# A change to a kernel

A Trainium2 kernel in raw Bass. Each change is traced through the code before it is run; then its result is given, and at the end why.

## The inputs

From the reference program:

~~~python
kernel_name = 'mk_adj_resnorm_d4_adj_64_10cda7'
~~~

The reference program's inputs, by name, type and shape:

~~~text
x: float32 [4096, 64]
adj: float32 [4096, 4096]
L0_gnn_weight: float32 [4, 64, 64]
L1_gnn_W_gat: float32 [64, 64]
L1_gnn_a_gat: float32 [128, 1]
L1_gnn_w_ih_e: float32 [192, 128]
L1_gnn_w_hh_e: float32 [192, 64]
L1_gnn_b_ih_e: float32 [192]
L1_gnn_b_hh_e: float32 [192]
L1_gnn_w_ih_n: float32 [192, 64]
L1_gnn_w_hh_n: float32 [192, 64]
L1_gnn_b_ih_n: float32 [192]
L1_gnn_b_hh_n: float32 [192]
L2_gnn_weight: float32 [64, 64]
L2_gnn_bias: float32 [64]
L3_gnn_weight: float32 [64, 64]
L3_gnn_bias: float32 [64]
~~~

## The kernel

This version passes the check below. Parts that the changes do not touch are left out, as marked.

~~~python
from contextlib import ExitStack
import numpy as np
import concourse.bass as bass
from concourse import mybir
ALU = mybir.AluOpType
ACT = mybir.ActivationFunctionType
AX_X = mybir.AxisListType.X
F32 = mybir.dt.float32
BF16 = mybir.dt.bfloat16
I16 = mybir.dt.int16
U8 = mybir.dt.uint8
P = 128
N = 4096
F = 64
NB = N // P
QC = 1024
NQ = N // QC
GB = 4
NS = NB // GB
HALF = 512
CB = QC // P
RING = 4
SLOTS = NQ * NS
# ... lines 24 to 29 left out
TINY_Q = 2.0 ** -63
MIN_NORM = 1e-15
TANH_CLIP = 1.0 - 1e-5
def adjacency_stack(nc, adjT, x, xT, cheb_w, gatWT, gat_a2, wieT, wheT, bie, bhe, winT, whnT, bin_, bhn,
                    w2, b2, w3, b3, out, upto=9):
    adj_slots = adjT.rearrange("(g k p) (q c) -> p g k q c", k=GB, p=P, c=QC)
    codes_dram = nc.dram_tensor("codes", [SLOTS, P, GB * QC], U8, kind="Internal").ap()
    ctx = ExitStack()
    with ctx:
        def sb(name, shape, dt=F32):
            return ctx.enter_context(nc.sbuf_tensor(name, shape, dt))
        def sem(name):
            return ctx.enter_context(nc.semaphore(name))
        ps = ctx.enter_context(nc.psum_tensor("ps", [P, 8, HALF], F32))
        WORK = 26 * 1024
        ring = sb("ring", [P, RING, GB, QC])
        X = sb("X", [P, NB, F])
        Y = sb("Y", [P, NB, F])
# ... lines 48 to 55 left out
        stats = sb("stats", [P, 10, NB])
        work = sb("work", [P, WORK])
        ident = sb("ident", [P, P])
# ... lines 59 to 77 left out
        b2_sb = sb("b2_sb", [P, F])
        b3_sb = sb("b3_sb", [P, F])
        fold = sb("fold", [P, F])
        minus_two = sb("minus_two", [P, 1])
        at = [0]
        def carve(words, reset=None):
            if reset is not None:
                at[0] = reset
            a = at[0]
            at[0] += words
            assert at[0] <= WORK, at[0]
            return work[:, a:a + words]
        T1 = carve(NB * F, 0).rearrange("p (b f) -> p b f", f=F)
# ... lines 91 to 104 left out
        parts = carve(NB * 3 * F // 2).bitcast(BF16).rearrange("p (b n) -> p b n", n=3 * F)
# ... lines 106 to 108 left out
        own = carve(GB * P).rearrange("p (k c) -> p k c", k=GB)
        gate = carve(CB * 2 * F).rearrange("p (c g f) -> p c g f", c=CB, g=2)
        small = carve(16 * 2 * CB).rearrange("p (i c n) -> p i c n", i=16, c=CB)
        code_in = carve(4 * QC, 0).bitcast(U8).rearrange("p (r k c) -> p r k c", r=4, k=GB)
# ... lines 113 to 119 stand in the diff
        near = carve(4 * QC).rearrange("p (u c) -> p u c", u=4)
# ... lines 121 to 128 stand in the diff
        mirror_f = turn_in[:].rearrange("p (h c) -> p h c", h=2)
        split_rest = [Y[:], support]
# ... lines 131 to 154 left out
        def round_unit(J, u):
# ... lines 156 to 158 left out
            I = ((J + 1) % NQ if off else J)
# ... lines 160 to 206 left out
        product_ready = [sem(f"product_ready{p}") for p in range(3)]
        product_copied = [sem(f"product_copied{p}") for p in range(3)]
        turned = [sem(f"turned{p}") for p in range(3)]
        turn_read = [sem(f"turn_read{p}") for p in range(3)]
        counts_ready = sem("counts_ready")
        counts_copied = sem("counts_copied")
        counts_turned = sem("counts_turned")
        counts_read = sem("counts_read")
        turn_steps = [sem(f"turn_steps{p}") for p in range(3)]
        norm_steps = [sem(f"norm_steps{l}") for l in range(4)]
        norm_root = [sem(f"norm_root{l}") for l in range(4)]
        normed = [sem(f"normed{l}") for l in range(4)]
        out_stored = sem("out_stored")
        row_steps = sem("row_steps")
        row_ready = sem("row_ready")
# ... lines 222 to 230 stand in the diff
        negs_made = sem("negs_made")
        signs_made = sem("signs_made")
        rect_ready = sem("rect_ready")
        pair_used = sem("pair_used")
        sums_copied = sem("sums_copied")
        x_q_ready = sem("x_q_ready")
# ... lines 237 to 244 left out
        layer1_sum = sem("layer1_sum")
# ... lines 246 to 252 left out
        support_read = sem("support_read")
# ... lines 254 to 263 stand in the diff
        dist_ready = sem("dist_ready")
# ... lines 265 to 278 left out
        agg_added = sem("agg_added")
        plus_made = sem("plus_made")
        agg_turned = sem("agg_turned")
        agg_read = sem("agg_read")
        tail_steps = sem("tail_steps")
        tail_act = sem("tail_act")
        moveT_ready = sem("moveT_ready")
        moveT_copied = sem("moveT_copied")
        moved_ready = sem("moved_ready")
        N_PUTS = 19
        G_SCORES = 10
# ... lines 290 to 297 stand in the diff
# ... lines 298 to 303 left out
        def _(sp):
# ... lines 305 to 324 left out
            with sp.Fori(1, NQ) as q:
                for s in range(NS):
                    wait_then_load(0, q, s, ring_used, q * NS + (s - RING + 1))
            for p in (1, 2):
                with sp.Fori(0, NQ) as q:
                    for s in range(NS):
                        wait_then_load(p, q, s, ring_used, q * NS + (p * SLOTS + s - RING + 1))
            if upto < 1:
                return
            for s in range(NS):
                if s < RING:
                    wait_then_load(3, 0, s, ring_used, 3 * SLOTS + s - RING + 1)
                else:
                    wait_then_load(3, 0, s, pair_used, 2 + 2 * (s - RING + 1))
            with sp.Fori(1, NQ) as q:
                for s in range(NS):
                    wait_then_load(3, q, s, pair_used, q * (2 * NS) + (2 + 2 * (s - RING + 1)))
            if upto < 2:
# ... lines 343 to 349 stand in the diff
                sp.dma_start(code_in[:, r].rearrange("p k c -> p (k c)"), src).then_inc(code_loaded[r], 16)
            for s in range(NS):
                if s >= RING:
                    sp.wait_ge(decay_dve, s - RING + 1)
                    sp.wait_ge(decay_act, s - RING + 1)
                load_codes(0, s)
            with sp.Fori(1, NQ) as q:
                for s in range(NS):
                    sp.wait_ge(decay_dve, q * NS + (s - RING + 1))
                    sp.wait_ge(decay_act, q * NS + (s - RING + 1))
                    sp.sem_inc(load_turns, 1)
                    load_codes(q, s)
            if upto < 3:
                return
            def load_pair(J, I, r):
                rows, cols = (J, I) if r < 2 else (I, J)
                src = adj_slots[:, bass.ds(rows * 2 + r % 2, 1), :, bass.ds(cols, 1), :].rearrange(
                    "p a k b c -> p (a k) (b c)")
                sp.dma_start(ring[:, r], src).then_inc(loaded[r], 16)
            for r in (0, 1):
                sp.wait_ge(pair_used, 2 + 2 * (SLOTS - RING + r + 1))
# ... lines 371 to 399 left out
        def _(pool):
            steps = [0]
            def step(ins):
                steps[0] += 1
                ins.then_inc(pool_steps, 1)
                pool.wait_ge(pool_steps, steps[0])
# ... lines 406 to 428 left out
            def stage(p, src, done):
                def work(q, first):
                    for s in range(NS):
# ... lines 432 to 435 left out
                        nc.gpsimd.tensor_copy(stage_f[:, s % 2, :, 0:F],
                                              src[:, bass.ds(g * GB, GB), :]).then_inc(done, 1)
                quarters(pool, work)
            pool.wait_ge(x_in, 32)
            stage(0, X, staged[0])
            pool.wait_ge(turn_read[0], NQ + 1)
            stage(1, T1, staged[1])
            pool.wait_ge(turn_read[1], NQ + 1)
# ... lines 444 to 450 stand in the diff
                nc.gpsimd.tensor_copy(x_q, X[:, bass.ds((n - 1) * CB, CB), :]).then_inc(x_q_ready, 1)
# ... lines 452 to 457 stand in the diff
                    nc.gpsimd.tensor_copy(stage_f[:, s % 2, :, 0:F],
                                          X[:, bass.ds(g * GB, GB), :]).then_inc(staged_parts[0], 1)
                    nc.gpsimd.tensor_copy(stage_b[:, s % 2], parts[:, bass.ds(g * GB, GB), :]).then_inc(
                        staged_parts[0], 1)
                    if s == 1 and not first:
                        stage_x(q)
# ... lines 464 to 472 stand in the diff
                    nc.gpsimd.tensor_copy(stage_b[:, s % 2], parts[:, s * GB:(s + 1) * GB, :]).then_inc(
                        staged_parts[1], 1)
# ... lines 475 to 481 stand in the diff
# ... lines 482 to 514 left out
        def _(pe):
# ... lines 516 to 562 left out
            for p in range(3):
                def work(q, first):
                    for s in range(NS):
# ... lines 566 to 573 left out
                        for i in range(GB):
# ... lines 575 to 588 left out
                            mm = nc.tensor.matmul(ps[F:2 * F, h, :], stage_f[:, t, kb, 0:F], ring[:, r, kb, cols],
                                                  start=start, stop=stop)
                        mm.then_inc(ring_used, 1)
                        if s == 1 and not first:
                            turn(p, q)
                quarters(pe, work, lambda: turn(p, NQ))
            if upto < 1:
                return
            pe.sem_inc(pair_used, 2)
            pe.wait_ge(turn_read[2], NQ + 1)
            pe.wait_ge(rows_read, NQ)
            def project(n):
                pe.wait_ge(x_q_ready, n)
                pe.wait_ge(sums_copied, n * 4)
                pe.sem_inc(turn_turns, 1)
# ... lines 604 to 620 left out
            def work(q, first):
                for s in range(NS):
                    r, t = s % RING, s % 2
                    pe.wait_ge(staged_parts[0], q * (2 * NS) + 2 * (s + 1))
                    for pair in range(2):
# ... lines 626 to 628 left out
                        for i in range(2):
# ... lines 630 to 632 left out
                            for h in range(2):
# ... lines 634 to 638 left out
                                for m in range(3):
# ... lines 640 to 642 left out
                                    mm = nc.tensor.matmul(ps[F:P, 2 + h, :], part, less[:, pair, i, cols],
                                                          start=start and m == 0, stop=stop and m == 2)
                        mm.then_inc(pair_used, 1)
                    if s == 1 and not first:
                        project(q)
# ... lines 648 to 663 stand in the diff
                                          start=True, stop=True)
                mm.then_inc(support_ready, 1)
            pe.wait_ge(support_read, NQ)
# ... lines 667 to 673 left out
            def work(q, first):
                for s in range(NS):
# ... lines 676 to 686 left out
                    for k in (0, 2):
                        for h in range(2):
                            for i in range(2):
                                w = decay[:, t, k + i, h * HALF:(h + 1) * HALF].bitcast(BF16)
                                mm = nc.tensor.matmul(ps[i * F:(i + 1) * F, h, :], stage_b[:, t, k + i, 2 * F:3 * F], w,
                                                      start=False, stop=s == NS - 1 and k == 2)
                    mm.then_inc(decay_used, 1)
                    if s == 1 and not first:
                        fold_sums(q)
# ... lines 696 to 713 stand in the diff
# ... lines 714 to 716 left out
                mm.then_inc(mirrored, 1)
# ... lines 718 to 723 left out
            def unit_step(at):
# ... lines 725 to 764 left out
                if v and v.off:
# ... lines 766 to 773 left out
# ... lines 774 to 809 stand in the diff
            def put(dst, src):
                act.dma_start(dst, src).then_inc(consts_in, 16)
            act.dma_start(X[:], x).then_inc(x_in, 16)
# ... lines 813 to 848 left out
            with act.Fori(1, NQ + 1) as n:
                act.wait_ge(ring_used, n * NS + SLOTS)
                act.wait_ge(counts_turned, n)
                nc.scalar.activation(count_in, ps[0:F, 6:8, :], ACT.Copy).then_inc(counts_copied, 1)
                copy_product(act, 1, n)
            with act.Fori(1, NQ + 1) as n:
                copy_product(act, 2, n)
# ... lines 856 to 862 stand in the diff
                act.wait_ge(att_ready, (n - 1) * CB + 1)
                nc.scalar.activation(turn_in[:, HALF:QC], ps[:, 3, :], ACT.Copy).then_inc(sums_copied, 1)
                nc.scalar.activation(weighted_in[:, HALF:QC], ps[:, 1, :], ACT.Copy).then_inc(sums_copied, 1)
# ... lines 866 to 902 left out
            def settle():
                copy_sums(NQ)
                copy_hidden(NQ)
                for i in range(3):
                    gate_part(NQ, i)
            quarters(act, sign_work, settle)
# ... lines 909 to 925 stand in the diff
                nc.scalar.activation(turn_in[:, HALF:QC], ps[:, 1, :], ACT.Copy).then_inc(sum2_copied, 1)
            def decay_work(q, first):
                for s in range(NS):
# ... lines 929 to 931 left out
                    nc.scalar.activation(decay[:, s % 2, 3, :], code_in[:, s % RING, 3, :], ACT.Copy,
                                         scale=128.0).then_inc(decay_act, 1)
                    if s == 0 and not first:
                        copy_sums2(q)
            quarters(act, decay_work, lambda: copy_sums2(NQ))
# ... lines 937 to 948 stand in the diff
                                     scale=minus_two[0:F + 2, :]).then_inc(staged_stat, 1)
            def unit_step(at):
                v = at(1)
# ... lines 952 to 980 left out
            for n in range(NQ):
# ... lines 982 to 992 stand in the diff
        def _(dve):
            V = nc.vector
            def steps_on(s, base=0):
                n = [0]
                def step(ins):
                    n[0] += 1
# ... lines 999 to 1017 stand in the diff
                V.tensor_copy(turn_w[:, p, 0:F], fold[:])
            V.tensor_tensor(w_first[:], cheb_sb[0:F, 0, :], cheb_sb[0:F, 2, :], ALU.subtract)
            V.tensor_tensor(turn_w[:, 0, F:P], cheb_sb[:, 1, :], cheb_sb[:, 3, :], ALU.subtract)
# ... lines 1021 to 1048 left out
            def read_turned(p, n):
# ... lines 1050 to 1059 left out
                if p == 1:
                    dve.wait_ge(counts_turned, n + 1)
                    V.tensor_copy(degrees[:, blocks, :],
                                  ps[:, 2, 0:2 * CB].rearrange("p (c n) -> p c n", n=2)).then_inc(counts_read, 1)
# ... lines 1064 to 1069 stand in the diff
            def rank_work(q, first):
# ... lines 1071 to 1131 left out
            for p, work in enumerate((rank_work, sign_work, row_work)):
                quarters(dve, work, lambda: settle(p))
                dve.wait_ge(turn_read[p], NQ + 1)
            norm(0)
# ... lines 1136 to 1150 stand in the diff
                dve.wait_ge(pair_used, n * (2 * NS) + 2)
# ... lines 1152 to 1159 left out
            def gate_part(n, i):
                count = [(0, G_SCORES, G_SUMS, G_NEW)[i]]
                def step(ins):
                    count[0] += 1
                    ins.then_inc(gate_steps, 1)
                    dve.wait_ge(gate_steps, (n - 1) * GATE_STEPS + count[0])
# ... lines 1166 to 1208 left out
                if i == 3:
# ... lines 1210 to 1213 left out
                    step(V.tensor_tensor(gate, gate, new_hid, ALU.add))
                    step(V.tensor_tensor(gate[:, :, 0, :], gate[:, :, 0, :], gate[:, :, 1, :], ALU.add))
                    step(V.tensor_tensor(gate[:, :, 0, :], gate[:, :, 0, :],
# ... lines 1217 to 1222 stand in the diff
                    dve.wait_ge(loaded[r], (q * 2 + (24 + s // RING + 1)) * 16)
                    if s < 2:
                        mine = own_blocks(ring[:, r], s)
# ... lines 1226 to 1249 left out
            def settle():
                copy_sums(NQ)
                copy_attention(NQ)
# ... lines 1253 to 1263 stand in the diff
                dve.wait_ge(sum2_turned, n)
                V.tensor_copy(turn_in[:, 0:HALF], ps[:, 0, :]).then_inc(sum2_copied, 1)
            def read_sums2(n):
                dve.wait_ge(sum2_turned, n + 1)
# ... lines 1268 to 1273 stand in the diff
                    if not (first and s < 2):
# ... lines 1275 to 1281 left out
            def settle2():
# ... lines 1283 to 1307 stand in the diff
                    dve.wait_ge(mirrored, v.offs * 2 + h - 1)
# ... lines 1309 to 1317 left out
            def unit_step(at):
# ... lines 1319 to 1360 left out
                v = at(3)
                if v and v.k == CB - 1:
                    dve.wait_ge(gathered, v.n + 1)
# ... lines 1364 to 1410 stand in the diff
    def turn(a):
        return np.ascontiguousarray(np.asarray(a).T)
    def nodes(a):
        return np.ascontiguousarray(np.asarray(a).reshape(NB, P, F).transpose(1, 0, 2))
# ... lines 1415 to 1436 left out
~~~

## The check

Each version is built for the chip and then run in the instruction-level simulator with its race detector on. The run must end, and the outputs must be finite and agree with the reference within bounds. A version can fail by a data race, a semaphore race, a deadlock, NaN or inf, wrong values, a read of memory that it has not written, or a refusal by the build. The simulator fills memory that was never written with NaN and refuses most reads of bytes that still belong to an earlier tile. The race detector takes semaphore waits and drains, with what follows from them, as order. Queue order serves between TensorE's matmuls and transposes, except in the row-tile case below; on another engine it does not order a compute instruction's write after an earlier compute instruction's read, whatever the distance. It also counts as data races, when nothing orders them, two engines on one PSUM bank and 32-partition quadrant, reads included; two matmuls from different row tiles of one tiling mode into one bank and quadrant; and two Pool instructions in which different Q7 cores both read or both write the same 16 partitions, the cores being counted from each operand's start partition. A wait on an engine's compute instruction covers its earlier compute instructions. Most reads of SBUF or PSUM bytes last written under another tensor's name are refused, padding included.

## Change 1, to the kernel above

~~~diff
--- before.py
+++ after.py
@@ -113,7 +113,8 @@
         decay = carve(4 * QC).bitcast(I16).rearrange("p (t k c) -> p t k c", t=2, k=GB)
         support = carve(NB * F).rearrange("p (b f) -> p b f", f=F)
         assert at[0] <= 2048 * 2 + 4096 + CB * 8 * F + CB * (6 * F + 2)
-        h2T = carve(2 * QC, at[0] + 4096)[0:F, :].rearrange("p (t c) -> p t c", t=2)
+        square_room = carve(CB * F, at[0] + 4096).rearrange("p (c f) -> p c f", f=F)
+        h2T = carve(2 * QC, at[0] - CB * F)[0:F, :].rearrange("p (t c) -> p t c", t=2)
         UT = carve(N, 0)[0:F + 2, :]
         VT = carve(N)[0:F + 2, :]
         aggT = carve(N)[0:F + 1, :]
@@ -121,8 +122,7 @@
         both = carve(4 * QC).rearrange("p (u c) -> p u c", u=4)
         scale = carve(4 * QC).rearrange("p (u c) -> p u c", u=4)
         denom = carve(2 * QC).rearrange("p (u c) -> p u c", u=2)
-        U = carve(NB * (F + 2), at[0] - 14 * QC).rearrange("p (b f) -> p b f", f=F + 2)
-        V_ = carve(NB * (F + 2)).rearrange("p (b f) -> p b f", f=F + 2)
+        U = carve(NB * 98, at[0] - 14 * QC).rearrange("p (b f) -> p b f", f=98)
         moveT = carve(2 * QC, at[0])[0:F, :].rearrange("p (t c) -> p t c", t=2)
         stage_m = Y[:].rearrange("p b f -> p (b f)")[:, 0:2 * CB * (F + 1)].rearrange(
             "p (t c f) -> p t c f", t=2, c=CB)
@@ -222,9 +222,8 @@
         rows_turned = sem("rows_turned")
         rows_read = sem("rows_read")
         gat_ready = sem("gat_ready")
-        parts_steps = [sem(f"parts_steps{l}") for l in (1, 2)]
-        parts_act = [sem(f"parts_act{l}") for l in (1, 2)]
-        parts_ready = [sem(f"parts_ready{l}") for l in (1, 2)]
+        part_made = [[sem(f"part{m}_made{l}") for m in range(3)] for l in (1, 2)]
+        rest_made = [[sem(f"rest{m}_made{l}") for m in range(2)] for l in (1, 2)]
         staged_parts = [sem(f"staged_parts{l}") for l in (1, 2)]
         diag_cut = sem("diag_cut")
         diag_steps = sem("diag_steps")
@@ -254,10 +253,12 @@
         sum2_copied = sem("sum2_copied")
         sum2_turned = sem("sum2_turned")
         sum2_read = sem("sum2_read")
+        bias_added = sem("bias_added")
         ext_steps = sem("ext_steps")
         ext_ready = sem("ext_ready")
         uv_ready = sem("uv_ready")
-        uv_copied = sem("uv_copied")
+        ut_copied = sem("ut_copied")
+        vt_copied = sem("vt_copied")
         staged_rows = sem("staged_rows")
         staged_mirror = sem("staged_mirror")
         staged_stat = sem("staged_stat")
@@ -290,8 +291,10 @@
         G_SUMS = 22
         G_NEW = 25
         GATE_STEPS = 30
-        TAIL_NORM = NQ + 2
-        TAIL_AGG = 12
+        NORM_SUMS = 5
+        TAIL_FIRST = 6
+        TAIL_AGG = 8
+        TAIL_MOVED = 3
         def source_group(p, q, s):
             if p == 0:
                 return NS - 1 - s
@@ -343,7 +346,7 @@
                 return
             for t in range(2):
                 sp.wait_ge(codes_stored[t], NQ * NS // 2 * 16)
-            sp.wait_ge(normed[1], 1)
+            sp.wait_ge(pair_used, 2 + 2 * SLOTS)
             def load_codes(q, s):
                 r = s % RING
                 src = codes_dram[bass.ds(q * NS + s, 1)].rearrange("a p n -> p (a n)")
@@ -444,7 +447,6 @@
             stage(2, T2, staged[2])
             if upto < 1:
                 return
-            pool.wait_ge(parts_ready[0], 1)
             def stage_x(n):
                 pool.wait_ge(layer1_sum, n)
                 pool.sem_inc(stage_turns, 1)
@@ -452,6 +454,8 @@
             def work(q, first):
                 for s in range(NS):
                     g = source_group(3, q, s)
+                    if first and s % 2 == 0:
+                        pool.wait_ge(part_made[0][2], s // 2 + 1)
                     if not (first and s == 0):
                         pool.wait_ge(pair_used, q * (2 * NS) + 2 * s)
                     pool.sem_inc(stage_turns, 1)
@@ -464,9 +468,10 @@
             quarters(pool, work, lambda: stage_x(NQ))
             if upto < 2:
                 return
-            pool.wait_ge(parts_ready[1], 1)
             def work(q, first):
                 for s in range(NS):
+                    if first and s % 2 == 0:
+                        pool.wait_ge(part_made[1][2], s // 2 + 1)
                     if not (first and s < 2):
                         pool.wait_ge(decay_used, q * NS + s - 1)
                     pool.sem_inc(stage_turns, 1)
@@ -475,7 +480,7 @@
             quarters(pool, work)
             if upto < 3:
                 return
-            pool.wait_ge(ext_ready, 1)
+            pool.wait_ge(ext_ready, NQ)
             norm_plus = stats[:, 8, :]
             def unit_step(at):
                 u = at(0)
@@ -648,16 +653,20 @@
             quarters(pe, work, lambda: project(NQ))
             if upto < 2:
                 return
-            pe.wait_ge(normed[1], 1)
             pe.wait_ge(hid_read, NB)
             pe.wait_ge(att_read, NB)
-            for n in range(NQ):
+            def turn_rows(n):
+                pe.wait_ge(normed[1], n + 1)
                 if n >= 2:
                     pe.wait_ge(h2T_copied, n - 1)
                 for c in range(CB):
                     bank = 2 * (n % 2) + c // 4
                     mm = nc.tensor.transpose(ps[0:F, bank, (c % 4) * P:(c % 4 + 1) * P], X[:, n * CB + c, :], ident[:])
                 mm.then_inc(h2T_ready, 1)
+            turn_rows(0)
+            for n in range(NQ):
+                if n + 1 < NQ:
+                    turn_rows(n + 1)
                 pe.wait_ge(h2T_copied, n + 1)
                 for c in range(CB):
                     mm = nc.tensor.matmul(ps[:, 4 + n, c * F:(c + 1) * F], h2T[:, n % 2, c * P:(c + 1) * P], w2_sb[:],
@@ -696,18 +705,18 @@
             quarters(pe, work, lambda: fold_sums(NQ))
             if upto < 3:
                 return
-            pe.wait_ge(ext_ready, 1)
             pe.wait_ge(sum2_read, NQ + 1)
-            for n in range(2 * NQ):
-                src = (U, V_)[n % 2]
+            for n in range(NQ):
+                pe.wait_ge(ext_ready, n + 1)
                 if n >= 2:
-                    pe.wait_ge(uv_copied, n - 1)
+                    pe.wait_ge(ut_copied, n - 1)
+                    pe.wait_ge(vt_copied, n - 1)
                 for c in range(CB):
                     bank = 2 * (n % 2) + c // 4
-                    mm = nc.tensor.transpose(ps[0:F + 2, bank, (c % 4) * P:(c % 4 + 1) * P],
-                                             src[:, n // 2 * CB + c, :], ident[:])
+                    mm = nc.tensor.transpose(ps[0:98, bank, (c % 4) * P:(c % 4 + 1) * P], U[:, n * CB + c, :], ident[:])
                 mm.then_inc(uv_ready, 1)
-            pe.wait_ge(uv_copied, 2 * NQ)
+            pe.wait_ge(ut_copied, NQ)
+            pe.wait_ge(vt_copied, NQ)
             def mirror_products(v, h):
                 for c in range(GB):
                     mm = nc.tensor.matmul(ps[0:F + 1, 7, v.k % GB * P:(v.k % GB + 1) * P],
@@ -774,36 +783,45 @@
                     mirror_products(v, 0)
             run_units(pe, unit_step)
             pe.wait_ge(agg_added, ADDS)
-            for b in range(NB):
-                mm = nc.tensor.matmul(ps[:, b // GB, b % GB * (F + 1):(b % GB + 1) * (F + 1)],
-                                      aggT[:, b * P:(b + 1) * P], ident[0:F + 1, 0:F + 1], start=True, stop=True)
-            mm.then_inc(agg_turned, 1)
-            pe.wait_ge(tail_steps, TAIL_AGG)
             for n in range(NQ):
-                if n >= 2:
-                    pe.wait_ge(moveT_copied, n - 1)
+                for b in range(n * CB, (n + 1) * CB):
+                    mm = nc.tensor.matmul(ps[:, b // GB, b % GB * (F + 1):(b % GB + 1) * (F + 1)],
+                                          aggT[:, b * P:(b + 1) * P], ident[0:F + 1, 0:F + 1], start=True, stop=True)
+                mm.then_inc(agg_turned, 1)
+            def turn_agg(n):
+                pe.wait_ge(tail_steps, TAIL_FIRST + (n + 1) * TAIL_AGG)
                 for c in range(CB):
-                    bank = 2 * (n % 2) + c // 4
-                    mm = nc.tensor.transpose(ps[0:F, bank, (c % 4) * P:(c % 4 + 1) * P], Y[:, n * CB + c, :], ident[:])
+                    mm = nc.tensor.transpose(ps[0:F, 2 * n + c // 4, (c % 4) * P:(c % 4 + 1) * P],
+                                             Y[:, n * CB + c, :], ident[:])
                 mm.then_inc(moveT_ready, 1)
+            turn_agg(0)
+            for n in range(NQ):
+                if n + 1 < NQ:
+                    turn_agg(n + 1)
                 pe.wait_ge(moveT_copied, n + 1)
                 for c in range(CB):
-                    mm = nc.tensor.matmul(ps[:, 4 + n, c * F:(c + 1) * F], moveT[:, n % 2, c * P:(c + 1) * P],
+                    mm = nc.tensor.matmul(ps[:, 2 * n, c * F:(c + 1) * F], moveT[:, n % 2, c * P:(c + 1) * P],
                                           w3_sb[0:F, :], start=True, stop=True)
                 mm.then_inc(moved_ready, 1)
         def copy_product(act, p, n):
             act.wait_ge(ring_used, n * NS + p * SLOTS)
             act.wait_ge(turned[p], n)
             nc.scalar.activation(turn_in[:, HALF:QC], ps[:, 1, :], ACT.Copy).then_inc(product_copied[p], 1)
-        def split_act(act, i, src, scale):
-            for m in range(3):
-                act.wait_ge(parts_steps[i], m)
-                if m == 0:
-                    act.wait_ge(normed[i], 1)
-                rest = src[:] if m == 0 else split_rest[i]
-                nc.scalar.activation(parts[:, :, m * F:(m + 1) * F], rest, ACT.Copy).then_inc(parts_act[i], 1)
+        def split_act(act, i, src, ready):
+            for t in range(NQ + 2):
+                for m in range(3):
+                    n = t - m
+                    if 0 <= n < NQ:
+                        blocks = slice(n * CB, (n + 1) * CB)
+                        if m == 0:
+                            act.wait_ge(ready, n + 1)
+                        else:
+                            act.wait_ge(rest_made[i][m - 1], n + 1)
+                        rest = (split_rest[i] if m else src)[:, blocks, :]
+                        nc.scalar.activation(parts[:, blocks, m * F:(m + 1) * F], rest, ACT.Copy).then_inc(
+                            part_made[i][m], 1)
         def norm_act(act, l):
-            act.wait_ge(norm_steps[l], 6)
+            act.wait_ge(norm_steps[l], NQ * NORM_SUMS + 1)
             nc.scalar.activation(stats[:, 4, :], stats[:, 3, :], ACT.Sqrt).then_inc(norm_root[l], 1)
         @block.scalar
         def _(act):
@@ -856,7 +874,7 @@
             norm_act(act, 0)
             if upto < 1:
                 return
-            split_act(act, 0, X, 1.0)
+            split_act(act, 0, X[:], normed[0])
             act.preload_act_table_set("exp_and_others")
             def copy_sums(n):
                 act.wait_ge(pair_used, n * (2 * NS) + 2)
@@ -909,17 +927,20 @@
             norm_act(act, 1)
             if upto < 2:
                 return
-            for n in range(NQ):
+            def copy_rows(n):
                 act.wait_ge(h2T_ready, n + 1)
                 if n >= 2:
                     act.wait_ge(support_ready, n - 1)
                 nc.scalar.activation(h2T[:, n % 2, :], ps[0:F, 2 * (n % 2):2 * (n % 2) + 2, :], ACT.Copy).then_inc(
                     h2T_copied, 1)
+            copy_rows(0)
+            for n in range(NQ):
+                if n + 1 < NQ:
+                    copy_rows(n + 1)
                 act.wait_ge(support_ready, n + 1)
                 nc.scalar.activation(support[:, n * CB:(n + 1) * CB, :].rearrange("p c f -> p (c f)"), ps[:, 4 + n, :],
                                      ACT.Copy, scale=CODE_SCALE).then_inc(support_read, 1)
-            act.wait_ge(support_read, NQ)
-            split_act(act, 1, support, 1.0)
+            split_act(act, 1, support, support_read)
             def copy_sums2(n):
                 act.wait_ge(decay_used, n * NS)
                 act.wait_ge(sum2_turned, n)
@@ -937,12 +958,12 @@
             norm_act(act, 2)
             if upto < 3:
                 return
-            for n in range(2 * NQ):
+            for n in range(NQ):
                 act.wait_ge(uv_ready, n + 1)
-                dst = (UT, VT)[n % 2]
-                nc.scalar.activation(dst[:, n // 2 * QC:(n // 2 + 1) * QC],
-                                     ps[0:F + 2, 2 * (n % 2):2 * (n % 2) + 2, :], ACT.Copy).then_inc(uv_copied, 1)
-            act.wait_ge(uv_copied, 2 * NQ)
+                nc.scalar.activation(UT[:, n * QC:(n + 1) * QC], ps[0:F + 2, 2 * (n % 2):2 * (n % 2) + 2, :],
+                                     ACT.Copy).then_inc(ut_copied, 1)
+            act.wait_ge(ut_copied, NQ)
+            act.wait_ge(vt_copied, NQ)
             act.preload_act_table_set("natural_log_exp_and_others")
             def stage_stat(J, k):
                 nc.scalar.activation(stat[:, k // GB, :], UT[:, bass.ds(J * QC + k * P, GB * P)], ACT.Copy,
@@ -982,11 +1003,11 @@
                 act.wait_ge(moveT_ready, n + 1)
                 if n >= 2:
                     act.wait_ge(moved_ready, n - 1)
-                nc.scalar.activation(moveT[:, n % 2, :], ps[0:F, 2 * (n % 2):2 * (n % 2) + 2, :], ACT.Copy).then_inc(
+                nc.scalar.activation(moveT[:, n % 2, :], ps[0:F, 2 * n:2 * n + 2, :], ACT.Copy).then_inc(
                     moveT_copied, 1)
-            act.wait_ge(tail_steps, TAIL_AGG + TAIL_NORM)
+            act.wait_ge(tail_steps, TAIL_FIRST + NQ * (TAIL_AGG + TAIL_MOVED))
             nc.scalar.activation(stats[:, 1, :], stats[:, 0, :], ACT.Sqrt).then_inc(tail_act, 1)
-            act.wait_ge(tail_steps, TAIL_AGG + TAIL_NORM + 1)
+            act.wait_ge(tail_steps, TAIL_FIRST + NQ * (TAIL_AGG + TAIL_MOVED) + 1)
             nc.scalar.activation(stats[:, 3, :], stats[:, 2, :], ACT.Tanh).then_inc(tail_act, 1)
             norm_act(act, 3)
         @block.vector
@@ -999,19 +1020,31 @@
                     ins.then_inc(s, 1)
                     dve.wait_ge(s, base + n[0])
                 return step
+            def norm_sums(l, n, squares):
+                count = [0]
+                def step(ins):
+                    count[0] += 1
+                    ins.then_inc(norm_steps[l], 1)
+                    dve.wait_ge(norm_steps[l], (n - 1) * NORM_SUMS + count[0])
+                blocks = bass.ds((n - 1) * CB, CB)
+                rows = Y[:, blocks, :]
+                step(V.tensor_reduce(stats[:, 0, blocks], rows, AX_X, ALU.add))
+                step(V.tensor_scalar(stats[:, 1, blocks], stats[:, 0, blocks], 1.0 / F, None, ALU.mult))
+                step(V.tensor_tensor(rows, rows, stats[:, 1, blocks].unsqueeze(2).broadcast_to([P, CB, F]),
+                                     ALU.subtract))
+                step(V.tensor_tensor(squares, rows, rows, ALU.mult))
+                step(V.tensor_reduce(stats[:, 2, blocks], squares, AX_X, ALU.add))
+                assert count[0] == NORM_SUMS
             def norm(l):
-                step = steps_on(norm_steps[l])
-                wide = [P, NB, F]
-                step(V.tensor_reduce(stats[:, 0, :], Y[:], AX_X, ALU.add))
-                step(V.tensor_scalar(stats[:, 1, :], stats[:, 0, :], 1.0 / F, None, ALU.mult))
-                step(V.tensor_tensor(Y[:], Y[:], stats[:, 1, :].unsqueeze(2).broadcast_to(wide), ALU.subtract))
-                step(V.tensor_tensor(X[:], Y[:], Y[:], ALU.mult))
-                step(V.tensor_reduce(stats[:, 2, :], X[:], AX_X, ALU.add))
+                step = steps_on(norm_steps[l], NQ * NORM_SUMS)
                 step(V.tensor_scalar(stats[:, 3, :], stats[:, 2, :], 1.0 / F, EPS, ALU.mult, ALU.add))
                 dve.wait_ge(norm_root[l], 1)
                 step(V.reciprocal(stats[:, 5, :], stats[:, 4, :]))
-                V.tensor_tensor(X[:], Y[:], stats[:, 5, :].unsqueeze(2).broadcast_to(wide),
-                                ALU.mult).then_inc(normed[l], 1)
+                for n in range(NQ):
+                    blocks = slice(n * CB, (n + 1) * CB)
+                    V.tensor_tensor(X[:, blocks, :], Y[:, blocks, :],
+                                    stats[:, 5, blocks].unsqueeze(2).broadcast_to([P, CB, F]),
+                                    ALU.mult).then_inc(normed[l], 1)
             dve.wait_ge(consts_in, N_PUTS * 16)
             dve.wait_ge(consts_made, 1)
             for p in range(3):
@@ -1064,6 +1097,8 @@
                 if p == 2:
                     dve.wait_ge(rows_turned, n)
                     V.tensor_copy(edge_sum[:, blocks], ps[:, 2, 0:CB]).then_inc(rows_read, 1)
+                    dve.wait_ge(turn_read[2], n + 1)
+                    norm_sums(0, n, T1[:, blocks, :])
             def settle(p):
                 copy_product_dve(p, NQ)
                 read_turned(p, NQ)
@@ -1136,15 +1171,17 @@
             if upto < 1:
                 return
             def split(i, src):
-                for m in range(2):
-                    dve.wait_ge(parts_act[i], m + 1)
-                    rest = src if m == 0 else split_rest[i]
-                    V.tensor_tensor(split_rest[i], rest, parts[:, :, m * F:(m + 1) * F],
-                                    ALU.subtract).then_inc(parts_steps[i], 1)
-                    dve.wait_ge(parts_steps[i], m + 1)
-                dve.wait_ge(parts_act[i], 3)
-                dve.sem_inc(parts_ready[i], 1)
-            dve.wait_ge(normed[0], 1)
+                for t in range(NQ + 1):
+                    for m in range(2):
+                        n = t - m
+                        if 0 <= n < NQ:
+                            blocks = slice(n * CB, (n + 1) * CB)
+                            dve.wait_ge(part_made[i][m], n + 1)
+                            if m:
+                                dve.wait_ge(rest_made[i][0], n + 1)
+                            rest = (split_rest[i] if m else src)[:, blocks, :]
+                            V.tensor_tensor(split_rest[i][:, blocks, :], rest, parts[:, blocks, m * F:(m + 1) * F],
+                                            ALU.subtract).then_inc(rest_made[i][m], 1)
             split(0, X[:])
             V.memset(hT[F:F + 1, :], 1.0)
             def copy_sums(n):
@@ -1217,6 +1254,8 @@
                                          diag[:, blocks].unsqueeze(2).broadcast_to([P, CB, F]), ALU.mult))
                     assert count[0] == GATE_STEPS
                     V.tensor_tensor(Y[:, blocks, :], gate[:, :, 0, :], x_q, ALU.add).then_inc(layer1_sum, 1)
+                    dve.wait_ge(layer1_sum, n + 1)
+                    norm_sums(1, n, own.rearrange("p k (g f) -> p (k g) f", f=F))
             def sign_work(q, first):
                 for s in range(NS):
                     r = s % RING
@@ -1253,11 +1292,9 @@
                 for i in range(4):
                     gate_part(NQ, i)
             quarters(dve, sign_work, settle)
-            dve.wait_ge(layer1_sum, NQ + 1)
             norm(1)
             if upto < 2:
                 return
-            dve.wait_ge(support_read, NQ)
             split(1, support)
             def copy_sums2(n):
                 dve.wait_ge(decay_used, n * NS)
@@ -1268,6 +1305,11 @@
                 blocks = bass.ds((n - 1) * CB, CB)
                 V.tensor_tensor(Y[:, blocks, :], ps[:, 4, :].rearrange("p (c f) -> p c f", f=F), X[:, blocks, :],
                                 ALU.add).then_inc(sum2_read, 1)
+                dve.wait_ge(sum2_read, n + 1)
+                V.tensor_tensor(Y[:, blocks, :], Y[:, blocks, :], b2_sb[:].unsqueeze(1).broadcast_to([P, CB, F]),
+                                ALU.add).then_inc(bias_added, 1)
+                dve.wait_ge(bias_added, n)
+                norm_sums(2, n, square_room)
             def decay_work(q, first):
                 for s in range(NS):
                     dve.wait_ge(code_loaded[s % RING], (q * 2 + (s // RING + 1)) * 16)
@@ -1283,25 +1325,32 @@
                 copy_sums2(NQ)
                 read_sums2(NQ)
             quarters(dve, decay_work, settle2)
-            dve.wait_ge(sum2_read, NQ + 1)
-            V.tensor_tensor(Y[:], Y[:], b2_sb[:].unsqueeze(1).broadcast_to([P, NB, F]), ALU.add).then_inc(sum2_read, 1)
-            dve.wait_ge(sum2_read, NQ + 1 + 1)
             norm(2)
             if upto < 3:
                 return
-            dve.wait_ge(normed[2], 1)
             step = steps_on(ext_steps)
             norm2 = stats[:, 6, :]
-            step(V.tensor_tensor(Y[:], X[:], X[:], ALU.mult))
-            step(V.tensor_reduce(norm2, Y[:], AX_X, ALU.add))
-            for rows, a, b in ((U, F, F + 1), (V_, F + 1, F)):
-                step(V.tensor_copy(rows[:, :, 0:F], X[:]))
-                step(V.tensor_copy(rows[:, :, a:a + 1], norm2.unsqueeze(2)))
-                step(V.memset(rows[:, :, b:b + 1], 1.0))
-            step(V.tensor_scalar(stats[:, 8, :], norm2, 1.0, None, ALU.add))
+            step(V.memset(U[:, :, F:98], 0.0))
+            step(V.memset(U[:, :, F + 1:F + 2], 1.0))
+            step(V.memset(U[:, :, 96:97], 1.0))
+            dve.wait_ge(normed[2], NQ)
+            for n in range(NQ):
+                blocks = slice(n * CB, (n + 1) * CB)
+                step(V.tensor_tensor(Y[:, blocks, :], X[:, blocks, :], X[:, blocks, :], ALU.mult))
+                step(V.tensor_reduce(norm2[:, blocks], Y[:, blocks, :], AX_X, ALU.add))
+                step(V.tensor_copy(U[:, blocks, 0:F], X[:, blocks, :]))
+                step(V.tensor_copy(U[:, blocks, F:F + 1], norm2[:, blocks].unsqueeze(2)))
+                step(V.tensor_copy(U[:, blocks, 97:98], norm2[:, blocks].unsqueeze(2)))
+                step(V.tensor_scalar(stats[:, 8, blocks], norm2[:, blocks], 1.0, None, ALU.add))
+                dve.sem_inc(ext_ready, 1)
             step(V.memset(aggT, 0.0))
-            dve.sem_inc(ext_ready, 1)
-            dve.wait_ge(uv_copied, 2 * NQ)
+            for n in range(NQ):
+                dve.wait_ge(uv_ready, n + 1)
+                banks = ps[:, 2 * (n % 2):2 * (n % 2) + 2, :]
+                V.tensor_copy(VT[0:F, n * QC:(n + 1) * QC], banks[0:F])
+                V.tensor_copy(VT[F:F + 2, n * QC:(n + 1) * QC], banks[96:98]).then_inc(vt_copied, 1)
+            dve.wait_ge(ut_copied, NQ)
+            dve.wait_ge(vt_copied, NQ)
             def mirror_weights(v, h):
                 dve.wait_ge(g_turned, v.offs * 2 + h + 1)
                 if v.has_off(1):
@@ -1364,47 +1413,63 @@
                     add(bass.ds(v.I * QC, QC), ps[0:F + 1, 4:6, :].rearrange("p h c -> p (h c)"),
                         v.adds + (2 if v.off else 0))
             run_units(dve, unit_step)
-            dve.wait_ge(agg_turned, 1)
-            for i in range(NB // GB):
-                sums = ps[:, i, 0:GB * (F + 1)].rearrange("p (c f) -> p c f", f=F + 1)
-                V.tensor_copy(Y[:, GB * i:GB * (i + 1), :], sums[:, :, 0:F]).then_inc(agg_read, 1)
-                V.tensor_copy(stats[:, 7, GB * i:GB * (i + 1)], sums[:, :, F]).then_inc(agg_read, 1)
-            dve.wait_ge(agg_read, 2 * NB // GB)
             step = steps_on(tail_steps)
-            wide = [P, NB, F]
-            room = near[:].rearrange("p u c -> p (u c)")[:, 0:NB * F].rearrange("p (b f) -> p b f", f=F)
+            wide = [P, CB, F]
+            rooms = [t[:].rearrange("p u c -> p (u c)")[:, 0:NB * F].rearrange("p (b f) -> p b f", f=F)
+                     for t in (near, scale)]
+            room, squares = rooms
             s_dot, s_own, s_b, s_kappa = (stats[:, i, :] for i in (0, 1, 2, 3))
-            step(V.tensor_tensor(room, X[:], Y[:], ALU.mult))
-            step(V.tensor_reduce(s_dot, room, AX_X, ALU.add))
-            step(V.scalar_tensor_tensor(s_own, s_dot, 2.0, stats[:, 7, :], ALU.mult, ALU.subtract))
             step(V.tensor_scalar(s_b, norm2, -1.0, 1.0, ALU.mult, ALU.add))
-            step(V.tensor_tensor(room, X[:], s_own.unsqueeze(2).broadcast_to(wide), ALU.mult))
-            step(V.tensor_tensor(Y[:], Y[:], s_b.unsqueeze(2).broadcast_to(wide), ALU.mult))
-            step(V.tensor_tensor(Y[:], Y[:], room, ALU.add))
-            step(V.tensor_scalar(s_b, s_b, MIN_NORM, 0.5, ALU.max, ALU.mult))
+            step(V.tensor_scalar(s_kappa, s_b, MIN_NORM, 0.5, ALU.max, ALU.mult))
             step(V.tensor_scalar(s_dot, edge_sum[:], 1e-8, None, ALU.max))
             step(V.reciprocal(s_own, s_dot))
-            step(V.tensor_tensor(s_kappa, s_b, s_own, ALU.mult))
-            step(V.tensor_tensor(Y[:], Y[:], s_kappa.unsqueeze(2).broadcast_to(wide), ALU.mult))
+            step(V.tensor_tensor(s_kappa, s_kappa, s_own, ALU.mult))
+            step(V.tensor_tensor(s_b, s_b, s_kappa, ALU.mult))
             for n in range(NQ):
+                blocks = slice(n * CB, (n + 1) * CB)
+                rows, mine = Y[:, blocks, :], room[:, blocks, :]
+                dve.wait_ge(agg_turned, n + 1)
+                for b in (n * CB, n * CB + GB):
+                    sums = ps[:, b // GB, 0:GB * (F + 1)].rearrange("p (c f) -> p c f", f=F + 1)
+                    V.tensor_copy(Y[:, b:b + GB, :], sums[:, :, 0:F])
+                    mm = V.tensor_copy(stats[:, 7, b:b + GB], sums[:, :, F])
+                step(mm)
+                step(V.tensor_tensor(mine, X[:, blocks, :], rows, ALU.mult))
+                step(V.tensor_reduce(s_dot[:, blocks], mine, AX_X, ALU.add))
+                step(V.scalar_tensor_tensor(s_own[:, blocks], s_dot[:, blocks], 2.0, stats[:, 7, blocks],
+                                            ALU.mult, ALU.subtract))
+                step(V.tensor_tensor(s_own[:, blocks], s_own[:, blocks], s_kappa[:, blocks], ALU.mult))
+                step(V.tensor_tensor(mine, X[:, blocks, :], s_own[:, blocks].unsqueeze(2).broadcast_to(wide),
+                                     ALU.mult))
+                step(V.tensor_tensor(rows, rows, s_b[:, blocks].unsqueeze(2).broadcast_to(wide), ALU.mult))
+                step(V.tensor_tensor(rows, rows, mine, ALU.add))
+            for n in range(NQ):
+                blocks = slice(n * CB, (n + 1) * CB)
+                mine = room[:, blocks, :]
                 dve.wait_ge(moved_ready, n + 1)
-                step(V.tensor_tensor(room[:, n * CB:(n + 1) * CB, :], ps[:, 4 + n, :].rearrange("p (c f) -> p c f", f=F),
-                                     b3_sb[:].unsqueeze(1).broadcast_to([P, CB, F]), ALU.add))
-            step(V.tensor_tensor(Y[:], room, room, ALU.mult))
-            step(V.tensor_reduce(stats[:, 0, :], Y[:], AX_X, ALU.add))
+                step(V.tensor_tensor(mine, ps[:, 2 * n, :].rearrange("p (c f) -> p c f", f=F),
+                                     b3_sb[:].unsqueeze(1).broadcast_to(wide), ALU.add))
+                step(V.tensor_tensor(squares[:, blocks, :], mine, mine, ALU.mult))
+                step(V.tensor_reduce(stats[:, 0, blocks], squares[:, blocks, :], AX_X, ALU.add))
             dve.wait_ge(tail_act, 1)
             step(V.tensor_scalar(stats[:, 2, :], stats[:, 1, :], MIN_NORM, None, ALU.max))
             dve.wait_ge(tail_act, 2)
             step(V.reciprocal(stats[:, 4, :], stats[:, 2, :]))
             step(V.tensor_tensor(stats[:, 5, :], stats[:, 3, :], stats[:, 4, :], ALU.mult))
-            step(V.tensor_tensor(room, room, stats[:, 5, :].unsqueeze(2).broadcast_to(wide), ALU.mult))
-            step(V.tensor_tensor(Y[:], X[:], room, ALU.add))
+            for n in range(NQ):
+                blocks = slice(n * CB, (n + 1) * CB)
+                step(V.tensor_tensor(room[:, blocks, :], room[:, blocks, :],
+                                     stats[:, 5, blocks].unsqueeze(2).broadcast_to(wide), ALU.mult))
+                step(V.tensor_tensor(Y[:, blocks, :], X[:, blocks, :], room[:, blocks, :], ALU.add))
+                norm_sums(3, n + 1, squares[:, blocks, :])
             norm(3)
         @block.sync
         def _(sp):
-            sp.wait_ge(normed[min(upto, 3)], 1)
-            sp.dma_start(out, X[:]).then_inc(out_stored, 16)
-            sp.wait_ge(out_stored, 16)
+            for n in range(NQ):
+                blocks = slice(n * CB, (n + 1) * CB)
+                sp.wait_ge(normed[min(upto, 3)], n + 1)
+                sp.dma_start(out[:, blocks, :], X[:, blocks, :]).then_inc(out_stored, 16)
+            sp.wait_ge(out_stored, NQ * 16)
 def lay_out(x, adj, L0_gnn_weight, L1_gnn_W_gat, L1_gnn_a_gat, L1_gnn_w_ih_e, L1_gnn_w_hh_e, L1_gnn_b_ih_e,
             L1_gnn_b_hh_e, L1_gnn_w_ih_n, L1_gnn_w_hh_n, L1_gnn_b_ih_n, L1_gnn_b_hh_n, L2_gnn_weight, L2_gnn_bias,
             L3_gnn_weight, L3_gnn_bias):
~~~

### Trace

**Step 1. Hunks in order.**
- Carving: `square_room` (512 words) overlays the start of `h2T`. `U` grows to 98 columns, `V_` goes, and `moveT` moves down.
- Semaphores: `part_made`, `rest_made`, `bias_added`, `ut_copied` and `vt_copied` replace `parts_*` and `uv_copied`. New constants are NORM_SUMS 5, TAIL_FIRST 6, TAIL_MOVED 3; TAIL_AGG goes from 12 to 8.
- SP: code loads wait on `pair_used` instead of `normed[1]`.
- Pool: staging waits per quarter on `part_made`; units wait `ext_ready` NQ.
- PE: `turn_rows` is pipelined; 98-row transposes go into banks 0–3; the tail turns use banks 2n and 2n+1.
- ACT: `split_act` by quarter, `copy_rows` pipelined, only `UT` copied, new tail waits.
- DVE: `norm_sums` per quarter, `norm` per quarter, `split` by quarter, bias per quarter, `U` built per quarter, `VT` copied here, tail rewritten.
- Final SP: four output DMAs.

**Step 2. Norm counts.** `norm_sums` makes 5 steps, so four quarters give 20. `norm` starts at base 20; its first step makes 21, and `norm_act` waits `NQ * NORM_SUMS + 1` = 21. The reciprocal follows `norm_root` and waits 22. For n=1 the waits are 1..5, for n=3 they are 11..15, for n=4 they are 16..20. Each step waits for its own increment, so the same-engine read-after-write is closed by `dve.wait_ge(norm_steps[l], (n - 1) * NORM_SUMS + count[0])`.

**Step 3. Split pipeline.** Could ACT and DVE block each other? At t=0 ACT makes part 0 of quarter 0, and DVE makes `rest_made[i][0]`=1. At t=1 ACT makes part 0 of quarter 1, then part 1 of quarter 0 after that rest. DVE then makes rest 0 of quarter 1 and rest 1 of quarter 0 after `part_made[i][1]`>=1. At t=5 ACT ends with part 2 of quarter 3, waiting `rest_made[i][1]`>=4, which DVE reaches at its t=4. No cycle. The in-place overwrite of `split_rest` follows ACT's read through `dve.wait_ge(part_made[i][m], n + 1)`.

**Step 4. Pool staging.** In the second layer s=0 waits `part_made[1][2]`>=1 and reads blocks 0–3; s=6 waits 4 and reads 24–27, s=7 reads 28–31. That closes. In the first layer the group is `source_group(3, q, s)`, whose branch for 3 is left out; whether g equals s at q=0 cannot be read here.

**Step 5. Early code loads.** `pair_used` begins at 2 and gains 2 per slot, so 2 + 2*32 = 66 means every pair product has finished. `code_in` covers words 0–4095 of `work`, starting with `T1`. The users of those words late in the first layer are in left-out lines, so nothing is charged to this.

**Step 6. Row turning.** `turn_rows(2)` rewrites banks 0 and 1 after `h2T_copied`>=1. ACT's `copy_rows(2)` overwrites `h2T` slot 0 after `support_ready`>=1. PE gives `support_ready` 1 after `turn_rows(1)` and `h2T_copied`>=1, so there is no circle. `square_room` shares words with `h2T`, but DVE writes it only after the split, whose parts follow `support_read`; PE has then read that quarter, and ACT leaves its row loop only after `support_ready` NQ. Ordered.

**Step 7. Building U.** `U` takes 32*98 = 3136 words where two arrays took 4224. Columns are 0–63 rows of X, 64 norm2, 65 one, 66–95 zero, 96 one, 97 norm2. All 98 are written, and each step waits. `ext_ready` reaches n+1 only after quarter n is complete. VT's row 64 comes from PSUM row 96 (one) and row 65 from row 97 (norm2), the same values `V_` held. Values agree, and start partitions 64 and 96 are quadrant boundaries.

**Step 8. Copying UT and VT.** PE writes `ps[0:98, bank, ...]` in banks 0 and 1 for n=0, and raises `uv_ready` to 1. Two engines now wait on that same count:
- ACT: `act.wait_ge(uv_ready, n + 1)`, then reads `ps[0:F + 2, 2 * (n % 2):2 * (n % 2) + 2, :]`, partitions 0–65 of banks 0 and 1.
- DVE: `dve.wait_ge(uv_ready, n + 1)`, then reads `banks[0:F]`, partitions 0–63 of banks 0 and 1, and `banks[96:98]`.

Does anything order these reads? ACT raises `ut_copied` and DVE raises `vt_copied`. DVE waits `ut_copied` only after its whole loop, and ACT waits `vt_copied` only after its own. PE waits both for n>=2 before rewriting, which orders PE against the readers but not the readers against each other. The `aggT` memset in front of the DVE loop waits on `ext_steps`, which ACT does not raise.

Quadrants 0 and 1 of banks 0 and 1 are therefore read by ScalarE and VectorE without order. The Trainium skill's PSUM page says ScalarE-read against VectorE-read on one bank and quadrant raises a collision even though neither writes, and the check names reads as included. For n=1 the same holds in banks 2 and 3; for n=3 in banks 2 and 3 again. The old code had one reader, ACT, for both copies. The suspicion stands as a fault.

**Step 9. Tail counts.** Six steps come first, then 8 per quarter, matching `TAIL_FIRST + (n + 1) * TAIL_AGG`: 14 for n=0 and 38 for n=3. Three more per quarter give 6 + 44 = 50, which ACT awaits before the Sqrt, and 51 before the Tanh. PE turns banks 2n, 2n+1 after DVE has emptied them; ACT reads them before the products enter bank 2n by `moveT_copied`. DVE reads bank 2n after `moved_ready`. No two engines share a bank unordered there.

**Step 10. Tail memory and stores.** `near` begins at word 12288; `room` ends at 14336, `moveT` spans 15424–17472, and the squares lie in `scale`, from 20480. They are disjoint. The output DMAs read blocks after `normed` n+1, and the last wait is the full 64.

**Step 11. Weighing.** The left-out lines in steps 4 and 5 leave only possibilities. Step 8 rests wholly on printed lines and holds on every schedule, since no wait joins the two readers before they read. It is expected to be reported as a PSUM bank conflict between the ACT copy to `UT` and the DVE copy to `VT` at n=0. The forecast is a data race.

Verdict before the run: it fails with a data race (chance of passing: 3 in 100).

### Result

The version failed with a data race.

~~~text
PsumBankConflict: PSUM bank conflict (core 0): DVE READ(ps) and the earlier Activation READ(ps) both use PSUM bank 0, partitions 0-31, and nothing orders them: the earlier instruction is Activation instruction #520 and engine DVE is only synchronized with Activation instructions through #519.
Prior Instruction I-7776 : ACT Activation wait:S[uv_ready]>=1 out=[dt.float32@work_set:[[26624, 66], [1, 1024]]] in=[dt.float32@ps_set:[[4096, 66], [1, 1024]], 0, 1, 0] func=ActivationFunctionType.Copy  update:S[ut_copied]++1
Current Instruction I-10370 : DVE TensorCopy wait:S[uv_ready]>=1 out=[dt.float32@work_set+4096:[[26624, 64], [1, 1024]]] in=[dt.float32@ps_set:[[4096, 64], [1, 1024]]] 
~~~

## Trying a fix

Step 8 found it: ACT `I-7776` and DVE `I-10370` both read bank 0, partitions 0-31, after `uv_ready` 1. The readers need an order. Waiting on `ut_copied` gives DVE one, and covers `uv_ready` through ACT; making ACT wait on `vt_copied` would also serve.

~~~diff
--- before.py
+++ after.py
@@ -1346,5 +1346,5 @@
             step(V.memset(aggT, 0.0))
             for n in range(NQ):
-                dve.wait_ge(uv_ready, n + 1)
+                dve.wait_ge(ut_copied, n + 1)
                 banks = ps[:, 2 * (n % 2):2 * (n % 2) + 2, :]
                 V.tensor_copy(VT[0:F, n * QC:(n + 1) * QC], banks[0:F])
~~~

DVE reads a bank pair only after ACT's copy from it has completed, and ACT itself followed PE. PE still waits for both copies before rewriting the pair, so each later ACT read follows DVE's earlier one. ACT never waits on DVE inside its loop, so no circle arises. The remaining risk is a fault in the units or the rewritten tail that this early stop hid, such as the reuse of `scale`, whose users are left out. Chance of passing: 80 in 100.

The patched version passed the check.

The passing run confirms that ordering DVE's read behind ACT's removes the fault, and the check found no second one; the patched version was not run on a chip. The patch cures the fault. It gives up only the overlap of the two copies from one bank pair: ACT may still copy quarter n+1 while DVE copies quarter n. The division of the copies between the engines stays. ACT does follow DVE inside its loop, through PE's `vt_copied` waits: its copy n, for n>=2, needs DVE's copy n-2, which needs only ACT's copy n-2, so there is still no circle.

## Why change 1 failed

The rule that decides the case stands in the check's text: two engines on one PSUM bank and quadrant need an order, reads included. The Trainium skill's PSUM page agrees. Before the change ACT made both copies, so no second engine read these transposes.

A run on a chip could go wrong as well: that page reports `PSUM_COLLISION` and wrong data for a ScalarE read overlapping a VectorE read, and nothing kept these reads from overlapping.

The trace in hindsight. Step 8 decided it, and the run of the patched version bears it out. Steps 4 and 5 met left-out lines and charged nothing to them; the patched version passed with `part_made` and the `pair_used` load wait as change 1 wrote them, so neither doubt became a failure in the check.

To carry over. When two engines access PSUM, as when a copy that one engine made is divided between ScalarE and VectorE, check that waits or drains order their accesses on each bank and quadrant that both touch, reads included. Two waits on the same producer count order neither reader against the other.
